# A change to a kernel

A Trainium2 kernel in Tile. Each change is traced through the code before it is run; then its result is given, and at the end why.

## The kernel

This version passes the check below.

~~~python
import math
from contextlib import ExitStack
import concourse.bass as bass
import concourse.tile as tile
from concourse import mybir
from concourse.bass import ds, ts
from concourse.masks import make_identity
from concourse._compat import with_exitstack
FP = mybir.dt.float32
I32 = mybir.dt.int32
AF = mybir.ActivationFunctionType
ALU = mybir.AluOpType
AX = mybir.AxisListType
PSUM = bass.MemoryType.PSUM
P = 128
BLK = 16
EPS = 1e-5
STEPS = 2.0**22
LEAST = 2.0**22 + 2.0
BELOW = 1.0 - 2.0**-22
@with_exitstack
def kernel_body(ctx: ExitStack, tc: tile.TileContext, x, wqT, bq, wkT, bk, wvT, bv, woT, bo,
                        w_gate, w_up, w_down, out):
    nc = tc.nc
    NB, S, D = x.shape
    DE = wqT.shape[1]
    FF = w_gate.shape[0]
    NT = NB * S // P
    GT = 8
    NG = NT // GT
    KD = D // P
    KE = DE // P
    NR = -(-FF // P)
    LAST = FF - (NR - 1) * P
    HALF = FF // 2
    SCALE = 1.0 / math.sqrt(D)
    const = ctx.enter_context(tc.tile_pool(name="const", bufs=1))
    x_g = x.rearrange("b s d -> (b s) d").rearrange("(g p j) d -> g p j d", p=P, j=GT)
    out_g = out.rearrange("b s d -> (b s) d").rearrange("(g p j) d -> g p j d", p=P, j=GT)
    def ffn_pools(phase, stack, side):
        xp = stack.enter_context(tc.tile_pool(name=f"f{phase}_x", bufs=1, side=side))
        return xp, stack.enter_context(tc.tile_pool(name=f"f{phase}_h", bufs=1, side=side))
    p_big = ctx.enter_context(tc.tile_pool(name="p_big", bufs=2, space=PSUM))
    p_t = ctx.enter_context(tc.tile_pool(name="p_t", bufs=2, space=PSUM))
    p_acc = ctx.enter_context(tc.tile_pool(name="p_acc", bufs=2, space=PSUM))
    small = ctx.enter_context(tc.tile_pool(name="small", bufs=2))
    ffn0 = ctx.enter_context(ExitStack())
    ffn0_pools = ffn_pools(0, ffn0, "right")
    prep = ctx.enter_context(ExitStack())
    wpool = prep.enter_context(tc.tile_pool(name="wprep", bufs=1, side="right"))
    xs = [const.tile([P, GT, D], FP, tag=f"x{g}", name=f"x{g}") for g in range(NG)]
    nc.scalar.dma_start(out=xs[0][:, 0:4, :], in_=x_g[0][:, 0:4, :])
    w_nat = []
    for name, w in (("gate", w_gate), ("up", w_up)):
        t = wpool.tile([P, NR, D], FP, tag=f"n_{name}", name=f"n_{name}")
        nc.gpsimd.memset(t[LAST:P, NR - 1, :], 0.0)
        nc.sync.dma_start(
            out=t[:, 0:NR - 1, :], in_=w[0:(NR - 1) * P, :].rearrange("(r p) k -> p r k", p=P)
        )
        nc.sync.dma_start(out=t[0:LAST, NR - 1, :], in_=w[(NR - 1) * P:FF, :])
        w_nat.append(t)
    wq_sb = wpool.tile([P, KD, DE], FP, tag="wq", name="wq_sb")
    wk_sb = wpool.tile([P, KD, DE], FP, tag="wk", name="wk_sb")
    wv_sb = wpool.tile([P, KD, DE], FP, tag="wv", name="wv_sb")
    wo_sb = wpool.tile([P, KE, D], FP, tag="wo", name="wo_sb")
    for t, w in ((wq_sb, wqT), (wk_sb, wkT), (wv_sb, wvT), (wo_sb, woT)):
        nc.sync.dma_start(out=t, in_=w.rearrange("(k p) e -> p k e", p=P))
    wd_nat = wpool.tile([P, KD, FF], FP, tag="n_down", name="n_down")
    nc.sync.dma_start(out=wd_nat, in_=w_down.rearrange("(r p) k -> p r k", p=P))
    nc.sync.dma_start(out=xs[0][:, 4:GT, :], in_=x_g[0][:, 4:GT, :])
    bq_sb = const.tile([P, KE], FP, tag="bq", name="bq_sb")
    bk_sb = const.tile([P, KE], FP, tag="bk", name="bk_sb")
    bv_sb = const.tile([P, KE], FP, tag="bv", name="bv_sb")
    bo_sb = wpool.tile([P, D], FP, tag="bo", name="bo_sb")
    nc.scalar.dma_start(out=bq_sb, in_=bq)
    nc.scalar.dma_start(out=bk_sb, in_=bk)
    nc.scalar.dma_start(out=bv_sb, in_=bv.rearrange("(c p) -> p c", p=P))
    nc.scalar.dma_start(out=bo_sb, in_=bo.partition_broadcast(P))
    for g in range(1, NG):
        nc.sync.dma_start(out=xs[g], in_=x_g[g])
    ident = const.tile([P, P], FP, tag="ident", name="ident")
    make_identity(nc, ident)
    ones = const.tile([P, P], FP, tag="ones", name="ones")
    nc.gpsimd.memset(ones, 1.0)
    tiny = const.tile([P, 1], FP, tag="tiny", name="tiny")
    nc.gpsimd.memset(tiny, 1e-12)
    wgu = const.tile([P, KD, 2 * FF], FP, tag="wgu", name="wgu")
    wd = const.tile([P, NR, D], FP, tag="wd", name="wd")
    wa = const.tile([P, KD, D], FP, tag="wa", name="wa")
    wvo = const.tile([P, KD, D], FP, tag="wvo", name="wvo")
    wkbq = const.tile([P, KD], FP, tag="wkbq", name="wkbq")
    wqbk = const.tile([P, D], FP, tag="wqbk", name="wqbk")
    bout = const.tile([P, D], FP, tag="bout", name="bout")
    bqbk = const.tile([P, 1], FP, tag="bqbk", name="bqbk")
    def quant(pool, y, n, tag, last, first=None):
        nb = n // BLK
        yb = y.rearrange("p (b k) -> p b k", k=BLK)
        scale = pool.tile([P, nb], FP, tag=f"{tag}_s", name=f"{tag}_s", bufs=2)
        nc.vector.tensor_reduce(scale, yb, AX.X, ALU.max, apply_absolute_value=True)
        nc.vector.scalar_tensor_tensor(scale, scale, 1.0 / 6.0, tiny.to_broadcast([P, nb]), ALU.mult, ALU.max)
        rec = pool.tile([P, nb], FP, tag=f"{tag}_r", name=f"{tag}_r", bufs=2)
        nc.vector.reciprocal(rec, scale)
        if first is None:
            nc.vector.scalar_tensor_tensor(
                yb, yb, BELOW, rec.unsqueeze(2).to_broadcast([P, nb, BLK]), ALU.mult, ALU.mult
            )
        else:
            nc.vector.scalar_tensor_tensor(rec, rec, BELOW, ones[:, 0:nb], ALU.mult, ALU.mult)
            first.tensor_tensor(yb, yb, rec.unsqueeze(2).to_broadcast([P, nb, BLK]), ALU.mult)
        m = pool.tile([P, n], FP, tag=f"{tag}_m", name=f"{tag}_m", bufs=2 if pool is wpool else 1)
        nc.scalar.activation(m, y, AF.Abs, scale=STEPS)
        nc.vector.scalar_tensor_tensor(y, m, LEAST, y, ALU.max, ALU.add)
        nc.vector.scalar_tensor_tensor(y, m, LEAST, y, ALU.max, ALU.subtract, reverse1=True)
        last.tensor_tensor(yb, yb, scale.unsqueeze(2).to_broadcast([P, nb, BLK]), ALU.mult)
    def normalise(pool, g, j0, n):
        mv = pool.tile([P, n, 2], FP, tag="mv", name=f"mv{g}_{j0}")
        for j in range(n):
            st = pool.tile([P, 6], FP, tag="bn", name=f"bn{g}_{j0 + j}")
            nc.vector.bn_stats(st, xs[g][:, j0 + j, :])
            nc.vector.bn_aggr(mv[:, j, :], st)
        var = pool.tile([P, n], FP, tag="var", name=f"var{g}_{j0}")
        nc.vector.tensor_scalar(var, mv[:, :, 1], EPS, None, ALU.add)
        sd = pool.tile([P, n], FP, tag="sd", name=f"sd{g}_{j0}")
        nc.scalar.activation(sd, var, AF.Sqrt)
        rstd = pool.tile([P, n], FP, tag="rstd", name=f"rstd{g}_{j0}")
        nc.vector.reciprocal(rstd, sd)
        nc.vector.tensor_tensor(sd, rstd, rstd, ALU.mult)
        nc.vector.tensor_tensor(sd, sd, var, ALU.mult)
        nc.vector.tensor_scalar(sd, sd, -0.5, 1.5, ALU.mult, ALU.add)
        nc.vector.tensor_tensor(rstd, rstd, sd, ALU.mult)
        shift = pool.tile([P, n], FP, tag="shift", name=f"shift{g}_{j0}")
        nc.vector.scalar_tensor_tensor(shift, mv[:, :, 0], -1.0, rstd, ALU.mult, ALU.mult)
        return j0, rstd, shift
    def normed(dst, g, j, stats):
        j0, rstd, shift = stats
        k = slice(j - j0, j - j0 + 1)
        nc.scalar.activation(dst, xs[g][:, j, :], AF.Identity, bias=shift[:, k], scale=rstd[:, k])
    n_bank = 0
    def bank(shape, name):
        nonlocal n_bank
        n_bank += 1
        pool, tag = ((p_t, "t"), (p_acc, "acc"))[n_bank % 2]
        return pool.tile(shape, FP, tag=tag, name=name)
    def chunk(r):
        return ds(min(r * P, FF - P), P)
    def gate_or_up(which):
        t = w_nat[which]
        quant(wpool, t.rearrange("p r k -> p (r k)"), NR * D, "qw", nc.gpsimd, nc.gpsimd)
        for kc in range(KD):
            for r0 in range(0, NR, 4):
                rs = range(r0, min(r0 + 4, NR))
                ps = bank([P, 4, P], f"wt{which}_{kc}_{r0}")
                for r in rs:
                    nc.tensor.transpose(ps[:, r - r0, :], t[:, r, ts(kc, P)], ident)
                n = min(FF - r0 * P, 4 * P)
                nc.scalar.copy(
                    wgu[:, kc, ds(which * FF + r0 * P, n)], ps.rearrange("p r k -> p (r k)")[:, 0:n]
                )
    def down():
        quant(wpool, wd_nat.rearrange("p r k -> p (r k)"), KD * FF, "qw", nc.gpsimd, nc.gpsimd)
        nc.gpsimd.memset(wd[0:P - LAST, NR - 1, :], 0.0)
        for ic in range(NR):
            ps = bank([P, KD, P], f"wtd{ic}")
            for r in range(KD):
                nc.tensor.transpose(ps[:, r, :], wd_nat[:, r, chunk(ic)], ident)
            p0 = 0 if ic < NR - 1 else P - LAST
            nc.scalar.copy(wd[p0:P, ic, :], ps.rearrange("p r k -> p (r k)")[p0:P, :])
    def fold():
        nat = {}
        for name, t in (("q", wq_sb), ("k", wk_sb), ("v", wv_sb)):
            e_sb = wpool.tile([P, KE, D], FP, tag=f"e_{name}", name=f"e_{name}")
            for c0 in range(0, KE, 2):
                ps = bank([P, 4, P], f"we_{name}{c0}")
                for c in range(2):
                    for kc in range(KD):
                        nc.tensor.transpose(ps[:, c * KD + kc, :], t[:, kc, ts(c0 + c, P)], ident)
                nc.scalar.copy(
                    e_sb[:, c0:c0 + 2, :].rearrange("p c d -> p (c d)"), ps.rearrange("p r k -> p (r k)")
                )
            nat[name] = e_sb
        for dst, left, right in ((wa, nat["q"], nat["k"]), (wvo, nat["v"], wo_sb)):
            for kc in range(KD):
                ps = bank([P, D], f"wm{kc}")
                for c in range(KE):
                    nc.tensor.matmul(
                        out=ps, lhsT=left[:, c, ts(kc, P)], rhs=right[:, c, :], start=(c == 0), stop=(c == KE - 1)
                    )
                nc.scalar.copy(dst[:, kc, :], ps)
        for kc in range(KD):
            ps = bank([P, 1], f"wb{kc}")
            for c in range(KE):
                nc.tensor.matmul(
                    out=ps, lhsT=nat["k"][:, c, ts(kc, P)], rhs=bq_sb[:, c:c + 1], start=(c == 0), stop=(c == KE - 1)
                )
            nc.scalar.copy(wkbq[:, kc:kc + 1], ps)
        for dst, row, right in ((wqbk, bk_sb, nat["q"]), (bout, bv_sb, wo_sb)):
            ps = bank([P, D], "wr")
            for c in range(KE):
                nc.tensor.matmul(
                    out=ps,
                    lhsT=row[:, c:c + 1].to_broadcast([P, P]),
                    rhs=right[:, c, :],
                    start=(c == 0),
                    stop=(c == KE - 1),
                )
            nc.scalar.copy(dst, ps)
        nc.gpsimd.tensor_tensor(bout, bout, bo_sb, ALU.add)
        bb = wpool.tile([P, KE], FP, tag="bb", name="bb")
        nc.gpsimd.tensor_tensor(bb, bq_sb, bk_sb, ALU.mult)
        ps = bank([P, KE], "wbb")
        nc.tensor.matmul(out=ps, lhsT=ones, rhs=bb, start=True, stop=True)
        nc.vector.tensor_reduce(bqbk, ps, AX.X, ALU.add)
    def ffn(phase, store, pools):
        XT = 4
        HT = 2
        xp, hp = pools
        stats = {}
        def inputs(i0):
            g, j0 = divmod(i0, GT)
            if i0 < GT:
                stats[g] = normalise(small, g, j0, XT)
            elif j0 == 0:
                stats[g] = normalise(small, g, 0, GT)
            xl = xp.tile([P, XT, D], FP, tag="xl", name=f"xl{phase}_{i0}")
            for u in range(XT):
                normed(xl[:, u, :], g, j0 + u, stats[g])
            quant(xp, xl.rearrange("p u d -> p (u d)"), XT * D, "qx", nc.gpsimd if i0 else nc.vector)
            xqT = xp.tile([P, XT, KD, P], FP, tag="xqT", name=f"xqT{phase}_{i0}", bufs=2)
            for u in range(0, XT, 2):
                ps = p_t.tile([P, 4, P], FP, tag="t", name=f"tx{phase}_{i0}_{u}")
                for v in range(2):
                    for kc in range(KD):
                        nc.tensor.transpose(ps[:, v * KD + kc, :], xl[:, u + v, ts(kc, P)], ident)
                nc.scalar.copy(
                    xqT[:, u:u + 2, :, :].rearrange("p u k t -> p (u k t)"), ps.rearrange("p r t -> p (r t)")
                )
            return xqT
        def products(i, xqT, h):
            halves = []
            for which in range(2):
                ps = p_big.tile([P, 2, 512], FP, tag="big", name=f"gu{phase}_{i}_{which}")
                for b2 in range(2):
                    for kc in range(KD):
                        nc.tensor.matmul(
                            out=ps[:, b2, 0:HALF],
                            lhsT=xqT[:, kc, :],
                            rhs=wgu[:, kc, ts(which * 2 + b2, HALF)],
                            start=(kc == 0),
                            stop=(kc == KD - 1),
                        )
                halves.append(ps[:, :, 0:HALF])
            gate, up = halves
            h = h.rearrange("p (c i) -> p c i", c=2)
            nc.scalar.activation(h, gate, AF.Silu)
            nc.vector.tensor_tensor(h, h, up, ALU.mult)
        def turn(i, hq):
            hqT = hp.tile([P, NR, P], FP, tag="hqT", name=f"hqT{phase}_{i}", bufs=2)
            for r0 in (0, 4):
                ps = p_t.tile([P, 4, P], FP, tag="t", name=f"th{phase}_{i}_{r0}")
                rs = range(r0, min(r0 + 4, NR))
                for r in rs:
                    nc.tensor.transpose(ps[:, r - r0, :], hq[:, chunk(r)], ident)
                nc.scalar.copy(hqT[:, r0:r0 + len(rs), :], ps[:, 0:len(rs), :])
            return i, hqT
        def back(i, hqT):
            g, j = divmod(i, GT)
            po = p_acc.tile([P, D], FP, tag="acc", name=f"po{phase}_{i}")
            for r in range(NR):
                nc.tensor.matmul(out=po, lhsT=hqT[:, r, :], rhs=wd[:, r, :], start=(r == 0), stop=(r == NR - 1))
            nc.vector.scalar_tensor_tensor(xs[g][:, j, :], po, 0.5, xs[g][:, j, :], ALU.mult, ALU.add)
            if store and i >= NT - HT:
                nc.sync.dma_start(out=out_g[g][:, j:j + 1, :], in_=xs[g][:, j:j + 1, :])
            elif store and j % 2 == 1:
                nc.sync.dma_start(out=out_g[g][:, j - 1:j + 1, :], in_=xs[g][:, j - 1:j + 1, :])
        units = [(i0, HT) for i0 in range(0, NT - HT, HT)] + [(i0, 1) for i0 in range(NT - HT, NT)]
        xqTs = {0: inputs(0)}
        yield
        pending = []
        turned = None
        for i0, n in units:
            if i0 % XT == 0 and i0 + XT < NT:
                xqTs[i0 + XT] = inputs(i0 + XT)
            h = hp.tile([P, n, FF], FP, tag="h", name=f"h{phase}_{i0}", bufs=3)
            x0 = i0 - i0 % XT
            for u in range(n):
                products(i0 + u, xqTs[x0][:, i0 + u - x0, :, :], h[:, u, :])
                if turned is not None:
                    back(*turned)
                turned = turn(*pending.pop(0)) if len(pending) > HT else None
                yield
            quant(hp, h.rearrange("p u i -> p (u i)"), n * FF, "qh", nc.gpsimd if n == HT else nc.vector)
            pending += [(i0 + u, h[:, u, :]) for u in range(n)]
        while turned is not None:
            following = turn(*pending.pop(0)) if pending else None
            back(*turned)
            turned = following
            yield
    tiles = S // P
    QG = 4
    Q = QG * P
    HQ = Q // 2
    NP = tiles // 2
    LAG = 2
    RING = NP // 2 + LAG
    groups = NT // QG
    class Batch:
        def __init__(self, b):
            self.b = b
            self.xT, self.xn, self.stats = {}, {}, {}
        def norm(self, dst, t):
            g, j = divmod(self.b * tiles + t, GT)
            if g not in self.stats:
                self.stats[g] = normalise(asmall, g, 0, GT)
            normed(dst, g, j, self.stats[g])
        def turned(self, p, kt):
            if p == 0:
                self.rc = asmall.tile([P, tiles], FP, tag="rc", name=f"rc{self.b}")
            nat = kt.tile([P, 2, D], FP, tag="nat", name=f"nat{self.b}_{p}", bufs=2)
            for v in range(2):
                self.norm(nat[:, v, :], 2 * p + v)
            ps = p_t.tile([P, KD, 2, P], FP, tag="t", name=f"txa{self.b}_{p}")
            for v in range(2):
                for kc in range(KD):
                    nc.tensor.transpose(ps[:, kc, v, :], nat[:, v, ts(kc, P)], ident)
            self.xT[p] = kt.tile([P, KD, 2, P], FP, tag="xT", name=f"xT{self.b}_{p}", bufs=NP)
            nc.scalar.copy(
                self.xT[p].rearrange("p c v t -> p (c v t)"), ps.rearrange("p c v t -> p (c v t)")
            )
            for v in range(2):
                own = kt.tile([P, D], FP, tag="own", name=f"own{self.b}_{p}_{v}")
                nc.vector.scalar_tensor_tensor(
                    own, nat[:, v, :], 1.0, wqbk, ALU.mult, ALU.mult, accum_out=self.rc[:, 2 * p + v:2 * p + v + 1]
                )
        def plain(self, p, kv):
            xn = kv.tile([P, 8, P], FP, tag="xn", name=f"xn{self.b}_{p}", bufs=NP)
            self.xn[p] = xn
            for v in range(2):
                self.norm(xn[:, 2 * v:2 * v + 2, :].rearrange("p c d -> p (c d)"), 2 * p + v)
            a11, a21, a12, a22, s1, s2, s3, s4 = (xn[:, k, :] for k in range(8))
            add = (nc.gpsimd if self.b else nc.vector).tensor_tensor
            add(s1, a21, a22, ALU.add)
            add(s3, a11, a21, ALU.subtract)
            add(s2, s1, a11, ALU.subtract)
            add(s4, a12, s2, ALU.subtract)
    def attention(batches, at, kt, late):
        class Group:
            pass
        def queries(gi):
            gr = Group()
            gr.i = gi
            b, k = divmod(gi, tiles // QG)
            gr.of = batches[b]
            gr.uT = kt.tile([P, KD, Q], FP, tag="uT", name=f"uT{gi}", bufs=2)
            for c in range(KD):
                ps = p_t.tile([P, 2, HQ], FP, tag="t", name=f"pu{gi}_{c}")
                for h in range(2):
                    for kc in range(KD):
                        nc.tensor.matmul(
                            out=ps[:, h, :],
                            lhsT=wa[:, kc, ts(c, P)],
                            rhs=gr.of.xT[2 * k + h][:, kc, :, :].rearrange("p v t -> p (v t)"),
                            start=(kc == 0),
                            stop=(kc == KD - 1),
                        )
                nc.scalar.activation(
                    gr.uT[:, c, :], ps.rearrange("p h q -> p (h q)"), AF.Identity, bias=wkbq[:, c:c + 1]
                )
            gr.rc = at.tile([P, QG], FP, tag="rc", name=f"rcg{gi}", bufs=2)
            nc.vector.tensor_scalar(gr.rc, gr.of.rc[:, ts(k, QG)], bqbk, None, ALU.add)
            gr.pieces = []
            return gr
        def scores(gr, s):
            n = gr.i * NP + s
            pool = at if n // RING % 2 == 0 else late["pool"]
            piece = pool.tile([P, 2, Q], FP, tag="st", name=f"st{gr.i}_{s}", bufs=RING)
            for v in range(2):
                ps = p_acc.tile([P, Q], FP, tag="acc", name=f"ps{gr.i}_{s}_{v}")
                for c in range(KD):
                    nc.tensor.matmul(
                        out=ps,
                        lhsT=gr.of.xT[s][:, c, v, :],
                        rhs=gr.uT[:, c, :],
                        start=(c == 0),
                        stop=(c == KD - 1),
                    )
                nc.scalar.copy(piece[:, v, :], ps)
                if s == 0 and v == 1:
                    gr.most = at.tile([P, Q], FP, tag="most", name=f"most{gr.i}")
                    nc.vector.tensor_tensor(gr.most, ps, piece[:, 0, :], ALU.max)
                elif s > 0:
                    nc.vector.tensor_tensor(gr.most, ps, gr.most, ALU.max)
            gr.pieces.append(piece)
        def peak(gr):
            pt = p_t.tile([P, QG, P], FP, tag="t", name=f"pm{gr.i}")
            for u in range(QG):
                nc.tensor.transpose(pt[:, u, :], gr.most[:, ts(u, P)], ident)
            gr.mx = at.tile([P, QG], FP, tag="mx", name=f"mx{gr.i}")
            nc.vector.tensor_reduce(gr.mx, pt, AX.X, ALU.max)
            nc.vector.tensor_tensor(gr.mx, gr.mx, gr.rc, ALU.add)
            nc.vector.tensor_tensor(gr.mx, gr.mx, gr.rc, ALU.subtract)
        def highest(gr):
            pt = p_t.tile([P, QG, P], FP, tag="t", name=f"pb{gr.i}")
            for u in range(QG):
                nc.tensor.transpose(pt[:, u, :], gr.mx[:, u:u + 1].to_broadcast([P, P]), ident)
            gr.top = late["pool"].tile([P, Q], FP, tag="top", name=f"top{gr.i}")
            nc.scalar.copy(gr.top, pt.rearrange("p u s -> p (u s)"))
        def weights(gr, s):
            piece = gr.pieces[s]
            nc.vector.tensor_tensor(piece, piece, gr.top.unsqueeze(1).to_broadcast([P, 2, Q]), ALU.subtract)
            nc.scalar.activation(piece, piece, AF.Exp, scale=SCALE)
            if s == 1:
                gr.sums = late["pool"].tile([P, 2, Q], FP, tag="sums", name=f"sums{gr.i}")
            if s > 0:
                nc.gpsimd.tensor_tensor(gr.sums, piece, gr.pieces[0] if s == 1 else gr.sums, ALU.add)
        def seven(gr):
            return gr.i < groups - 1
        def sums_of_weights(gr, s):
            piece = gr.pieces[s]
            t = late["pool"].tile([P, 4, HQ], FP, tag="tw", name=f"tw{gr.i}_{s}", bufs=2)
            nc.vector.tensor_tensor(
                t[:, 0:2, :], piece[:, :, HQ:Q], piece[:, 0, :].rearrange("p (h q) -> p h q", h=2), ALU.subtract
            )
            nc.vector.tensor_tensor(t[:, 2, :], piece[:, 1, HQ:Q], t[:, 0, :], ALU.subtract)
            nc.vector.tensor_tensor(t[:, 3, :], piece[:, 1, 0:HQ], t[:, 2, :], ALU.subtract)
            gr.t[s] = t
        def values(gr, s):
            xn, piece = gr.of.xn[s], gr.pieces[s]
            if not seven(gr):
                if s == 0:
                    gr.z = [p_acc.tile([P, Q], FP, tag="acc", name=f"z{gr.i}_{c}") for c in range(KD)]
                for v in range(2):
                    for c in range(KD):
                        nc.tensor.matmul(
                            out=gr.z[c],
                            lhsT=xn[:, 2 * v + c, :],
                            rhs=piece[:, v, :],
                            start=(s == 0 and v == 0),
                            stop=(s == NP - 1 and v == 1),
                        )
                return
            if s == 0:
                big = [p_big.tile([P, 2, 512], FP, tag="big", name=f"m{gr.i}_{k}") for k in range(2)]
                gr.m = [big[k // 4][:, k // 2 % 2, ds(k % 2 * HQ, HQ)] for k in range(7)]
            t = gr.t.pop(s)
            a11, a21, a12, a22, s1, s2, s3, s4 = (xn[:, k, :] for k in range(8))
            ahead = None
            for k, (left, right) in enumerate((
                (a11, piece[:, 0, 0:HQ]), (a12, piece[:, 1, 0:HQ]), (s4, piece[:, 1, HQ:Q]), (a22, t[:, 3, :]),
                (s1, t[:, 0, :]), (s2, t[:, 2, :]), (s3, t[:, 1, :]),
            )):
                first = s == 0 and k % 2 == 0
                last = s == NP - 1 and k in (1, 3, 5, 6)
                i = nc.tensor.matmul(out=gr.m[k], lhsT=left, rhs=right, start=first, stop=last)
                if s == 0 and k % 2 == 1:
                    tc.add_manual_dep(
                        i.ins, ahead.ins.name,
                        mybir.DependencyInfo(mybir.DependencyClass.NoSync, mybir.DependencyReason.DATA),
                        reason="flags of the bank",
                    )
                ahead = i
            del t
        def collect(gr):
            gr.zT = late["pool"].tile([P, KD, Q], FP, tag="zT", name=f"zT{gr.i}")
            if not seven(gr):
                for c in range(KD):
                    nc.scalar.copy(gr.zT[:, c, :], gr.z[c])
                return
            m1, m2, m3, m4, m5, m6, m7 = gr.m
            u = late["pool"].tile([P, 3, HQ], FP, tag="u", name=f"u{gr.i}")
            add = nc.vector.tensor_tensor
            nc.scalar.copy(u[:, 0, :], m1)
            add(u[:, 1, :], m6, u[:, 0, :], ALU.add)
            add(gr.zT[:, 0, 0:HQ], m2, u[:, 0, :], ALU.add)
            add(u[:, 2, :], m7, u[:, 1, :], ALU.add)
            add(u[:, 1, :], m5, u[:, 1, :], ALU.add)
            add(gr.zT[:, 1, 0:HQ], m4, u[:, 2, :], ALU.add)
            add(gr.zT[:, 0, HQ:Q], m3, u[:, 1, :], ALU.add)
            add(gr.zT[:, 1, HQ:Q], m5, u[:, 2, :], ALU.add)
        def totals(gr):
            one = late["pool"].tile([P, Q], FP, tag="top", name=f"all{gr.i}")
            nc.vector.tensor_tensor(one, gr.sums[:, 0, :], gr.sums[:, 1, :], ALU.add)
            pt = p_t.tile([P, QG, P], FP, tag="t", name=f"pl{gr.i}")
            for u in range(QG):
                nc.tensor.transpose(pt[:, u, :], one[:, ts(u, P)], ident)
            gr.rs = at.tile([P, QG], FP, tag="rs", name=f"rs{gr.i}", bufs=2)
            nc.vector.tensor_reduce(gr.rs, pt, AX.X, ALU.add)
            nc.vector.reciprocal(gr.rs, gr.rs)
        def close(gr):
            g, j = divmod(gr.i * QG, GT)
            xo = xs[g][:, j:j + QG, :]
            nc.gpsimd.tensor_tensor(xo, xo, bout.unsqueeze(1).to_broadcast([P, QG, D]), ALU.add)
            for u0 in range(0, QG, 2):
                po = p_t.tile([P, 2, D], FP, tag="t", name=f"poa{gr.i}_{u0}")
                for u in range(u0, u0 + 2):
                    for c in range(KD):
                        nc.tensor.matmul(
                            out=po[:, u - u0, :],
                            lhsT=gr.zT[:, c, ts(u, P)],
                            rhs=wvo[:, c, :],
                            start=(c == 0),
                            stop=(c == KD - 1),
                        )
                for u in range(u0, u0 + 2):
                    nc.vector.scalar_tensor_tensor(
                        xo[:, u, :], po[:, u - u0, :], gr.rs[:, u:u + 1], xo[:, u, :], ALU.mult, ALU.add
                    )
        todo = {0: queries(0)}
        closing = None
        for n in range(groups * NP + NP + LAG):
            gi, s = divmod(n, NP)
            if gi < groups:
                scores(todo[gi], s)
            if s == 0 and 0 < gi <= groups:
                todo[gi - 1].t = {}
                highest(todo[gi - 1])
                weights(todo[gi - 1], 0)
            if s + 1 < NP and 0 < gi <= groups:
                weights(todo[gi - 1], s + 1)
            if s == NP // 2 and gi + 1 < groups:
                todo[gi + 1] = queries(gi + 1)
            gv, sv = divmod(n + 1 - NP - LAG, NP)
            if 0 <= gv < groups and seven(todo[gv]):
                sums_of_weights(todo[gv], sv)
            if n >= NP + LAG:
                gv, sv = divmod(n - NP - LAG, NP)
                values(todo[gv], sv)
                if closing is not None:
                    totals(closing)
                    close(closing)
                    closing = None
                if sv == NP - 1:
                    closing = todo.pop(gv)
                    collect(closing)
            if s == NP - 1 and gi < groups:
                peak(todo[gi])
            yield
        totals(closing)
        close(closing)
    fold()
    stage = ffn(0, False, ffn0_pools)
    next(stage)
    gate_or_up(0)
    gate_or_up(1)
    next(stage)
    down()
    next(stage)
    prep.close()
    asmall = ctx.enter_context(tc.tile_pool(name="asmall", bufs=2, side="left"))
    at = ctx.enter_context(tc.tile_pool(name="at", bufs=1, side="left"))
    kt_stack = ctx.enter_context(ExitStack())
    kt = kt_stack.enter_context(tc.tile_pool(name="kt", bufs=1, side="left"))
    late = {}
    batches = [Batch(b) for b in range(NB)]
    att = attention(batches, at, kt, late)
    begun = 0
    done = 0
    for n, _ in enumerate(stage):
        if n >= tiles + 4 and begun < NP:
            batches[0].turned(begun, kt)
            begun += 1
        if n >= NT - 2:
            next(att)
            done += 1
    ffn0.close()
    late["pool"] = ctx.enter_context(tc.tile_pool(name="late", bufs=1, side="right"))
    per = tiles // QG * NP
    plain = [(done + p, 0, p) for p in range(NP)] + [(per + LAG + p + 1, 1, p) for p in range(NP)]
    stage = None
    for _ in att:
        done += 1
        p = done - (per - NP + 1)
        if NB > 1 and 0 <= p < NP:
            batches[1].turned(p, kt)
        for when, b, p in plain:
            if when == done - 1:
                batches[b].plain(p, late["pool"])
        if done == groups * NP:
            kt_stack.close()
            stage = ffn(1, True, ffn_pools(1, ctx, "left"))
            next(stage)
        elif done > groups * NP + LAG:
            next(stage)
    for _ in stage:
        pass
def kernel(L0_attn_hidden_states, L0_attn_Wq, L0_attn_bq, L0_attn_Wk, L0_attn_bk, L0_attn_Wv, L0_attn_bv,
           L0_attn_Wo, L0_attn_bo, L0_ffn_w_gate, L0_ffn_w_up, L0_ffn_w_down):
    import numpy as _np
    import concourse.bacc as _bacc
    from concourse.bass_utils import run_bass_kernel_spmd as _run
    def columns(v):
        return _np.asarray(v).reshape(-1, P).T
    given = {
        "x": L0_attn_hidden_states,
        "wqT": _np.asarray(L0_attn_Wq).T,
        "bq": columns(L0_attn_bq),
        "wkT": _np.asarray(L0_attn_Wk).T,
        "bk": columns(L0_attn_bk),
        "wvT": _np.asarray(L0_attn_Wv).T,
        "bv": L0_attn_bv,
        "woT": _np.asarray(L0_attn_Wo).T,
        "bo": L0_attn_bo,
        "w_gate": L0_ffn_w_gate,
        "w_up": L0_ffn_w_up,
        "w_down": L0_ffn_w_down,
    }
    nc = _bacc.Bacc("TRN2", target_bir_lowering=False, num_devices=1)
    arrays, args = {}, []
    for name, a in given.items():
        a = _np.ascontiguousarray(a)
        arrays[f"in_{name}_dram"] = a
        args.append(nc.dram_tensor(f"in_{name}_dram", a.shape, mybir.dt.from_np(a.dtype), kind="ExternalInput").ap())
    shape = _np.asarray(L0_attn_hidden_states).shape
    args.append(nc.dram_tensor("out_0_dram", shape, FP, kind="ExternalOutput").ap())
    with tile.TileContext(nc) as tc:
        kernel_body(tc, *args)
    r = _run(nc, [arrays], core_ids=[0])
    return r.results[0]["out_0_dram"]
~~~

## The check

Each version is built for the chip and then run in the instruction-level simulator with its race detector on. The run must end, and the outputs must be finite and agree with the reference within bounds. A version can fail by a data race, a semaphore race, a deadlock, NaN or inf, wrong values, a read of memory that it has not written, or a refusal by the build. The simulator fills memory that was never written with NaN and refuses most reads of bytes that still belong to an earlier tile. Tile gives a tile its slot at its first write; tiles of one tag take their slots in the order in which the code first writes them, while other ready work may be reordered; a deadlock over slots is found when the kernel is built.

## Change 1, to the kernel above

~~~diff
--- before.py
+++ after.py
@@ -1,5 +1,5 @@
 import math
-from contextlib import ExitStack
+from contextlib import ExitStack, nullcontext
 import concourse.bass as bass
 import concourse.tile as tile
 from concourse import mybir
@@ -39,7 +39,7 @@
     out_g = out.rearrange("b s d -> (b s) d").rearrange("(g p j) d -> g p j d", p=P, j=GT)
     def ffn_pools(phase, stack, side):
         xp = stack.enter_context(tc.tile_pool(name=f"f{phase}_x", bufs=1, side=side))
-        return xp, stack.enter_context(tc.tile_pool(name=f"f{phase}_h", bufs=1, side=side))
+        return xp, {"pool": stack.enter_context(tc.tile_pool(name=f"f{phase}_h", bufs=1, side=side))}
     p_big = ctx.enter_context(tc.tile_pool(name="p_big", bufs=2, space=PSUM))
     p_t = ctx.enter_context(tc.tile_pool(name="p_t", bufs=2, space=PSUM))
     p_acc = ctx.enter_context(tc.tile_pool(name="p_acc", bufs=2, space=PSUM))
@@ -213,7 +213,7 @@
     def ffn(phase, store, pools):
         XT = 4
         HT = 2
-        xp, hp = pools
+        xp, later = pools
         stats = {}
         def inputs(i0):
             g, j0 = divmod(i0, GT)
@@ -254,7 +254,7 @@
             nc.scalar.activation(h, gate, AF.Silu)
             nc.vector.tensor_tensor(h, h, up, ALU.mult)
         def turn(i, hq):
-            hqT = hp.tile([P, NR, P], FP, tag="hqT", name=f"hqT{phase}_{i}", bufs=2)
+            hqT = later["pool"].tile([P, NR, P], FP, tag="hqT", name=f"hqT{phase}_{i}", bufs=2)
             for r0 in (0, 4):
                 ps = p_t.tile([P, 4, P], FP, tag="t", name=f"th{phase}_{i}_{r0}")
                 rs = range(r0, min(r0 + 4, NR))
@@ -280,6 +280,7 @@
         for i0, n in units:
             if i0 % XT == 0 and i0 + XT < NT:
                 xqTs[i0 + XT] = inputs(i0 + XT)
+            hp = later["pool"]
             h = hp.tile([P, n, FF], FP, tag="h", name=f"h{phase}_{i0}", bufs=3)
             x0 = i0 - i0 % XT
             for u in range(n):
@@ -386,10 +387,11 @@
                 nc.scalar.copy(piece[:, v, :], ps)
                 if s == 0 and v == 1:
                     gr.most = at.tile([P, Q], FP, tag="most", name=f"most{gr.i}")
-                    nc.vector.tensor_tensor(gr.most, ps, piece[:, 0, :], ALU.max)
+                    seen = nc.vector.tensor_tensor(gr.most, ps, piece[:, 0, :], ALU.max)
                 elif s > 0:
-                    nc.vector.tensor_tensor(gr.most, ps, gr.most, ALU.max)
+                    seen = nc.vector.tensor_tensor(gr.most, ps, gr.most, ALU.max)
             gr.pieces.append(piece)
+            return seen
         def peak(gr):
             pt = p_t.tile([P, QG, P], FP, tag="t", name=f"pm{gr.i}")
             for u in range(QG):
@@ -477,8 +479,8 @@
             add(gr.zT[:, 0, HQ:Q], m3, u[:, 1, :], ALU.add)
             add(gr.zT[:, 1, HQ:Q], m5, u[:, 2, :], ALU.add)
         def totals(gr):
-            one = late["pool"].tile([P, Q], FP, tag="top", name=f"all{gr.i}")
-            nc.vector.tensor_tensor(one, gr.sums[:, 0, :], gr.sums[:, 1, :], ALU.add)
+            one = late["pool"].tile([P, 3, HQ], FP, tag="u", name=f"all{gr.i}").rearrange("p k q -> p (k q)")
+            nc.vector.tensor_tensor(one[:, 0:Q], gr.sums[:, 0, :], gr.sums[:, 1, :], ALU.add)
             pt = p_t.tile([P, QG, P], FP, tag="t", name=f"pl{gr.i}")
             for u in range(QG):
                 nc.tensor.transpose(pt[:, u, :], one[:, ts(u, P)], ident)
@@ -504,37 +506,39 @@
                     nc.vector.scalar_tensor_tensor(
                         xo[:, u, :], po[:, u - u0, :], gr.rs[:, u:u + 1], xo[:, u, :], ALU.mult, ALU.add
                     )
+        def behind(seen):
+            return tc.issue_after(seen) if seen is not None else nullcontext()
         todo = {0: queries(0)}
         closing = None
         for n in range(groups * NP + NP + LAG):
             gi, s = divmod(n, NP)
-            if gi < groups:
-                scores(todo[gi], s)
-            if s == 0 and 0 < gi <= groups:
-                todo[gi - 1].t = {}
-                highest(todo[gi - 1])
-                weights(todo[gi - 1], 0)
-            if s + 1 < NP and 0 < gi <= groups:
-                weights(todo[gi - 1], s + 1)
-            if s == NP // 2 and gi + 1 < groups:
-                todo[gi + 1] = queries(gi + 1)
-            gv, sv = divmod(n + 1 - NP - LAG, NP)
-            if 0 <= gv < groups and seven(todo[gv]):
-                sums_of_weights(todo[gv], sv)
-            if n >= NP + LAG:
-                gv, sv = divmod(n - NP - LAG, NP)
-                values(todo[gv], sv)
-                if closing is not None:
-                    totals(closing)
-                    close(closing)
-                    closing = None
-                if sv == NP - 1:
-                    closing = todo.pop(gv)
-                    collect(closing)
-            if s == NP - 1 and gi < groups:
-                peak(todo[gi])
-            yield
-        totals(closing)
+            seen = scores(todo[gi], s).ins if gi < groups else None
+            with behind(seen):
+                if s == 0 and 0 < gi <= groups:
+                    todo[gi - 1].t = {}
+                    highest(todo[gi - 1])
+                    weights(todo[gi - 1], 0)
+                if s + 1 < NP and 0 < gi <= groups:
+                    weights(todo[gi - 1], s + 1)
+                if s == NP // 2 and gi + 1 < groups:
+                    todo[gi + 1] = queries(gi + 1)
+                gv, sv = divmod(n + 1 - NP - LAG, NP)
+                if 0 <= gv < groups and seven(todo[gv]):
+                    sums_of_weights(todo[gv], sv)
+                if n >= NP + LAG:
+                    gv, sv = divmod(n - NP - LAG, NP)
+                    values(todo[gv], sv)
+                    if closing is not None:
+                        close(closing)
+                        closing = None
+                    if sv == NP - LAG:
+                        totals(todo[gv])
+                    if sv == NP - 1:
+                        closing = todo.pop(gv)
+                        collect(closing)
+                if s == NP - 1 and gi < groups:
+                    peak(todo[gi])
+            yield seen
         close(closing)
     fold()
     stage = ffn(0, False, ffn0_pools)
@@ -547,6 +551,7 @@
     prep.close()
     asmall = ctx.enter_context(tc.tile_pool(name="asmall", bufs=2, side="left"))
     at = ctx.enter_context(tc.tile_pool(name="at", bufs=1, side="left"))
+    xp = ctx.enter_context(tc.tile_pool(name="f1_x", bufs=1, side="left"))
     kt_stack = ctx.enter_context(ExitStack())
     kt = kt_stack.enter_context(tc.tile_pool(name="kt", bufs=1, side="left"))
     late = {}
@@ -565,19 +570,22 @@
     late["pool"] = ctx.enter_context(tc.tile_pool(name="late", bufs=1, side="right"))
     per = tiles // QG * NP
     plain = [(done + p, 0, p) for p in range(NP)] + [(per + LAG + p + 1, 1, p) for p in range(NP)]
-    stage = None
-    for _ in att:
+    hp = {}
+    stage = ffn(1, True, (xp, hp))
+    for seen in att:
         done += 1
         p = done - (per - NP + 1)
-        if NB > 1 and 0 <= p < NP:
-            batches[1].turned(p, kt)
-        for when, b, p in plain:
-            if when == done - 1:
-                batches[b].plain(p, late["pool"])
+        with tc.issue_after(seen) if seen is not None else nullcontext():
+            if NB > 1 and 0 <= p < NP:
+                batches[1].turned(p, kt)
+            for when, b, p in plain:
+                if when == done - 1:
+                    batches[b].plain(p, late["pool"])
+        if done == groups * NP - NP:
+            next(stage)
         if done == groups * NP:
             kt_stack.close()
-            stage = ffn(1, True, ffn_pools(1, ctx, "left"))
-            next(stage)
+            hp["pool"] = ctx.enter_context(tc.tile_pool(name="f1_h", bufs=1, side="left"))
         elif done > groups * NP + LAG:
             next(stage)
     for _ in stage:
~~~

### Trace

**Step 1. Hunks in order.**
- Import of `nullcontext`: host only.
- `ffn_pools` returns `(xp, {"pool": f_h pool})`. `ffn` unpacks `xp, later`, `turn` takes `hqT` from `later["pool"]`, and the unit loop sets `hp = later["pool"]`.
- `scores` returns `seen`, the last max on VectorE.
- `totals`: tile `one` moves from tag "top" to tag "u", shape [P, 3, HQ], of which Q columns are used.
- Attention loop: everything behind `scores` is under `tc.issue_after(seen)`, `totals` moves to `sv == NP - LAG`, and `yield seen` is added.
- Pool `f1_x` is opened on the left under `kt`. `f1_h` is opened after `kt` closes.
- Driver: `ffn(1)` is created early, its first `next` moves to `done == groups * NP - NP`, and `turned`/`plain` are under `issue_after`.

**Step 2. Shapes.** `setup_inputs` is not printed. The indexing forces KD = 2, so D = 256; `QG = 4` gives HQ = 256. The numbers below assume NB = 2, S = 2048, FF = 688: tiles 16, NP 8, NT 32, groups 8, RING 6, NR 6, LAST 48.

**Step 3. Is a name used before it is bound?** The first `next` of `ffn(1)` runs `inputs(0)` and yields. That touches `xp`, `small`, `p_t` and `xs[0]`, never `later`. `hp["pool"]` is set at done = 64, and the second `next` comes at done = 67, where `hp = later["pool"]` runs. `quant(hp, ...)` follows it in the same loop. In `scores`, v = 1 always binds `seen`. `scores(...).ins` matches the `i.ins` already used with `add_manual_dep`. The names hold.

**Step 4. Does the early `inputs(0)` read finished rows?** It reads `xs[0][:, 0:4, :]`, which is attention group 0. `collect(0)` is at n = 17 and `close(0)` at n = 18. The early call follows n = 55, so those adds are traced before it and the dependency is tracked. `inputs(4)` at done = 67 reads group 1, closed at n = 26. The number of `next` calls is as before: one early, then one per done from 67.

**Step 5. Are the sums complete when `totals(g)` runs?** `sv == 6` for group g falls at n = 8g+16. The last add, `weights(g, 7)`, is at n = 8g+14. For g = 7 it is 72 against 70. `gr.rs` (bufs=2) is read by `close` at 8g+18; complete.

**Step 6. Slot of `sums`, bufs=1.** At n = 8g+16, `weights(g+1, 1)` writes `sums` of g+1 before `totals(g)` is traced, and the latter is the old tile's last reader. Does `totals(g)` depend on that blocked write? It needs:
- the old sums;
- tag "u", whose last user is `collect(g-1)` at 8g+9;
- a `p_t` slot behind the `pb` tile of `highest(g+1)`, which needs only `mx` and a free "top", freed by `weights(g, 7)` at 8g+14;
- `seen` of n = 8g+16.

None waits on the new sums. The blocked GpSimd add waits for its slot while VectorE goes on. No cycle comes from this pair.

**Step 7. Do the `issue_after` edges close a cycle?** Each edge runs from a later VectorE instruction to `seen(n)`. What does `seen(n)` need? It needs acc slots freed by earlier scores, `uT`, at s = 0 the slot of `most` (read last by `peak` of the group before), and the slot of piece n-12. For n = 8g+16 that is group g, s = 4, read last by `values` at n = 8g+14 and by a `sums` add of group g. The worst case is piece n = 8g+20, which needs piece (g+1, 0). That piece waits for the first `sums` write of g+1, which waits for `totals(g)`, which waits for `seen(8g+16)`: earlier than 8g+20. The chain runs backward in n and ends. The context closes before each `yield`, so it does not leak into the ffn generator. When n is at least 64, `seen` is None and `nullcontext` applies.

**Step 8. Tag "u", bufs=1.** The order is all(g) at 8g+16, u(g) at 8g+17, all(g+1) at 8g+24. The transposes of `one` are traced before `collect` takes the slot, and collect's readers before the next `totals`. Only `one[:, 0:Q]` is written, and the transposes read `ts(0..3, P)`, columns 0 to 511. The unwritten 256 columns are never read. Moving off "top" also removes the wait for top(g+1).

**Step 9. `turned` and `plain` placement.** `turned(p)` of batch 1 follows n = 24+p. The xT slot's last reader, `scores(3, p)`, is at the same n and already traced. `queries(4)` at n = 28 reads xT[0] and xT[1], written after n = 24 and 25. Counting the tail of `ffn(0)` gives done = 5 at the start, so batch 0 `plain` covers n = 5..12 ahead of `values(0, 0)` at n = 10 and onward. Batch 1 `plain` follows n = 35+p, after `values(3, p)` at 34+p. The order is sound.

**Step 10. Tail with `z`.** `z` of group 7 holds both acc slots from n = 66 to `collect` at 73. `back` of tile 0, traced at done = 72, wants an acc slot. Tile 2's `th` tiles at done = 73 may hold both `p_t` slots, because `hqT` waits for `back`. Does anything before `collect(7)` need `p_t` behind them? `totals(7)` is traced at n = 72, ahead of them. `values(7, 7)` and `collect(7)` use no `p_t`. The chain opens.

**Step 11. SBUF bytes with `kt`, `late` and `f1_x` live.**
- const: 32768 + 96 + 1024 + 32 + 11008 + 6144 + 4096 + 32 + 2048 + 32 = 57280
- small 448, asmall 576
- at: 24576 + 2048 + 160 = 26784
- kt: 4096 + 16384 + 1024 + 8192 = 29696
- late: 24576 + 2048 + 4096 + 8192 + 32768 + 4096 + 3072 = 78848
- f1_x: 4096 + 512 + 512 + 4096 + 8192 = 17408

The sum is 211040. The Trainium skill (SBUF) gives about 208 KiB usable, so about 1,800 bytes remain. With `f1_h` (16512 + 6144 + 1408 + 5504 = 29568) in place of `kt` the sum is 210912. The previous peak was that figure, so growth is 128 bytes. Earlier, with `ffn0` (46976) in place of `late`, there is ample room. The result depends on the assumed shapes.

**Step 12. Pool order and reused bytes.** The left stack is asmall, at, f1_x, kt; `kt` closes as top before `f1_h` opens. The last `kt` readers, `scores(7, 7)` at n = 63, are traced before that. The stack order is legal.

**Step 13. Operands.** `one` stays on VectorE and TensorE in SBUF, with fp32 2-D slices. No new PSUM access or GpSimd operand appears.

**Step 14. Weighing.** No fault was found. The riskiest new access is the moved `totals`, reading `sums` in the iteration where the next group claims that slot. It is closed by `nc.vector.tensor_tensor(one[:, 0:Q], gr.sums[:, 0, :], gr.sums[:, 1, :], ALU.add)` depending only on earlier work. The remaining risks are the narrow space margin under assumed shapes and a slot deadlock missed in the trace. The forecast is a pass.

Verdict before the run: it passes the check (chance of passing: 84 in 100).

### Result

The version passed the check.

## Why change 1 passed

A near version deadlocked:

~~~text
DeadlockException: Deadlock detected!
Tile sums1_2536 (needed by I-2537, InstTensorTensor from kernel.py::415) is waiting for a slot of tag 'sums' of pool 'late' (bufs=1); all of that tag's slots are held by sums0_2286.
Tile all0_2611 (needed by I-2612, InstTensorTensor from kernel.py::482) is waiting for a slot of tag 'top' of pool 'late' (bufs=1); all of that tag's slots are held by top1_2530.
Tile st2_4_2661 (needed by I-2665, InstTensorCopy from kernel.py::386) is waiting for a slot of tag 'st' of pool 'late' (bufs=6); all of that tag's slots are held by st1_0_2264, st1_1_2295, st1_2_2320, st1_3_2354, st2_2_2584, st2_3_2636.
[cut]
~~~

From that version to this one (the hunks that bear on the fault; 7 others are left out):

~~~diff
--- before.py
+++ after.py
@@ -479,6 +480,6 @@
             add(gr.zT[:, 1, HQ:Q], m5, u[:, 2, :], ALU.add)
         def totals(gr):
-            one = late["pool"].tile([P, Q], FP, tag="top", name=f"all{gr.i}")
-            nc.vector.tensor_tensor(one, gr.sums[:, 0, :], gr.sums[:, 1, :], ALU.add)
+            one = late["pool"].tile([P, 3, HQ], FP, tag="u", name=f"all{gr.i}").rearrange("p k q -> p (k q)")
+            nc.vector.tensor_tensor(one[:, 0:Q], gr.sums[:, 0, :], gr.sums[:, 1, :], ALU.add)
             pt = p_t.tile([P, QG, P], FP, tag="t", name=f"pl{gr.i}")
             for u in range(QG):
@@ -529,7 +530,8 @@
                     values(todo[gv], sv)
                     if closing is not None:
-                        totals(closing)
                         close(closing)
                         closing = None
+                    if sv == NP - LAG:
+                        totals(todo[gv])
                     if sv == NP - 1:
                         closing = todo.pop(gv)
@@ -538,5 +540,4 @@
                     peak(todo[gi])
             yield seen
-        totals(closing)
         close(closing)
     fold()
~~~

The easiest place to break is the hand-over of the single `sums` slot. `sums` of group g+1 is first written while `totals(g)` still has to read the old tile.

The near version's run shows the cycle. `sums1` waits for `sums0`, whose last reader is `totals(0)`. Its `all0` waits for `top1`, because `one` used tag "top" (bufs=1). `top1` stays live until `weights(1, 7)`. The message names tiles, not instruction edges, so the remaining link is likely: `weights(1, 5)` and later sit in `issue_after` blocks at or behind `scores(2, 4)`. That `scores` needs `st2_4`, which waits for a slot held by `st1_0`. `st1_0` is read by the first add into `sums1`.

Now `one` takes tag "u": `tag="u", name=f"all{gr.i}"`. Its previous user is `collect(g-1)`, traced at n = 8g+9. `if sv == NP - LAG:` places `totals(g)` at n = 8g+16, after the last `sums` add at 8g+14 and before `collect(g)` takes "u" at 8g+17. Its edge reaches only the scores of 8g+16, while the piece that needs the new `sums` is at 8g+20.

The rule (a tag's tiles get slots in code order of first write, and a new one waits while all of that tag's slots are held) comes from the check's text and the message. The original kernel also used "top", but had no `issue_after` edge holding `weights` behind `scores`.

On a chip. No chip run of this version is shown, and a pass in the simulator leaves that open.

The trace in hindsight. The forecast was right. Steps 6, 7 and 8 decided it: the old `sums` reader, the backward chain from piece 8g+20 to the scores of 8g+16, and the "u" order. Step 8 noted that leaving "top" "removes the wait for top(g+1)" without following that wait into the cycle the near run printed. Steps 2 and 11 rest on assumed shapes. The message prints bufs=6 for `st`, which supports NP = 8. The result settles that the space fits and that no slot cycle is found in the build. It does not confirm the count of spare bytes. Whether the tag change alone would pass is not run; by the counts it likely would.

To carry over. When `issue_after` edges are added around single-slot tags, follow each new tile's slot to its last reader and that reader's edge, and check that the chain does not return to a tile waiting on the first. Borrowing a tag whose live tile is read several iterations later can close that loop.
